# A change to a kernel

A Trainium2 kernel in Tile for eight cores. Each change is traced through the code before it is run; then its result is given, and at the end why.

## The inputs

From the reference program:

~~~python
kernel_name = 'mk_conv_seq_d1_conv_nchw256_22ac59'
~~~

The reference program's inputs, by name, type and shape, before any split over the cores:

~~~text
x: bfloat16 [8, 256, 56, 56]
L0_conv_xq_w: bfloat16 [512, 128]
L0_conv_xq_b: bfloat16 [512]
L0_conv_xk_w: bfloat16 [512, 128]
L0_conv_xk_b: bfloat16 [512]
L0_conv_xv_w: bfloat16 [512, 128]
L0_conv_xv_b: bfloat16 [512]
L0_conv_xp_w: bfloat16 [128, 512]
L0_conv_xp_b: bfloat16 [128]
L0_conv_rel_x: bfloat16 [4, 3136]
L0_conv_yq_w: bfloat16 [512, 128]
L0_conv_yq_b: bfloat16 [512]
L0_conv_yk_w: bfloat16 [512, 128]
L0_conv_yk_b: bfloat16 [512]
L0_conv_yv_w: bfloat16 [512, 128]
L0_conv_yv_b: bfloat16 [512]
L0_conv_yp_w: bfloat16 [128, 512]
L0_conv_yp_b: bfloat16 [128]
L0_conv_rel_y: bfloat16 [4, 3136]
L0_conv_cp_w: bfloat16 [256, 256]
L0_conv_cp_b: bfloat16 [256]
L0_conv_m1_w: bfloat16 [512, 256]
L0_conv_m1_b: bfloat16 [512]
L0_conv_m2_w: bfloat16 [256, 512]
L0_conv_m2_b: bfloat16 [256]
L0_conv_ls1: bfloat16 [256, 1, 1]
L0_conv_ls2: bfloat16 [256, 1, 1]
~~~

## The kernel

This version passes the check below. Lines that stand in the diff are not repeated here, as marked.

~~~python
from contextlib import ExitStack
from concourse import bass, mybir
from concourse.libnrt import get_dma_mask_from_physical, logical_to_physical_core_id, PhysicalAddress
BF = mybir.dt.bfloat16
F32 = mybir.dt.float32
I32 = mybir.dt.int32
AF = mybir.ActivationFunctionType
ALU = mybir.AluOpType
AX = mybir.AxisListType
ET = mybir.EngineType
L = 56
ROWS = (0, 4, 1, 5, 2, 6, 3, 7)
NP = L * L
NPAD = 64 * L
G = 7
RG = 8
C = RG * L
SCALE = 128 ** -0.5
S_LO = 4.3e-18
# ... lines 20 to 25 stand in the diff
    nc = tc.nc
    out = outs[0]
    P = "L0_conv_"
    w = {k[len(P):]: v for k, v in ins.items() if k.startswith(P)}
    x = ins["x"]
    with ExitStack() as es:
        cp = es.enter_context(tc.sbuf_pool(name="const", bufs=1))
        fb = es.enter_context(tc.sbuf_pool(name="exact", bufs=1))
        st = es.enter_context(tc.sbuf_pool(name="stage", bufs=2))
# ... lines 35 to 44 stand in the diff
            wts[b] = cp.tile([128, 4, 4, 128], BF, name=f"wts{b}")
            wq[b] = wts[b][:, 0, :, :]
            wk[b] = wts[b][:, 1, :, :]
            wv[b] = wts[b][:, 2, :, :]
            wpT[b] = wts[b][:, 3, :, :]
            relt[b] = cp.tile([128, 4, L], BF, name=f"rel{b}")
            xs[b] = cp.tile([128, NPAD], BF, name=f"xs{b}")
        brow = cp.tile([32, 128], BF, name="brow")
        qrow = cp.tile([8, 128], BF, name="qrow")
        ROW = {}
        bias_dmas = {"yq_b": (qrow[0:4, :], w["yq_b"][:].rearrange("(n p) -> n p", p=128)), "xq_b": (qrow[4:8, :], w["xq_b"][:].rearrange("(n p) -> n p", p=128))}
        r0 = 0
        for nm, n in (("yv_b", 4), ("xv_b", 4), ("yp_b", 1), ("xp_b", 1), ("cp_b", 2), ("m1_b", 4), ("m2_b", 2), ("ls1", 2), ("ls2", 2)):
            ROW[nm] = r0
            src = w[nm]
            src = src[:, 0, 0] if nm.startswith("ls") else src[:]
            bias_dmas[nm] = (brow[r0:r0 + n, :], src.rearrange("(n p) -> n p", p=128))
            r0 += n
        NB = r0
        def bload(eng, nm):
            o, s = bias_dmas[nm]
            eng.dma_start(out=o, in_=s)
        def wload(eng, t, nm):
            eng.dma_start(out=t[:], in_=w[nm][:, :].rearrange("(n d) c -> d n c", d=128))
        def xload(eng, b, lo, hi):
            h0 = 0 if b == "x" else 128
            eng.dma_start(out=xs[b][:, lo * L:hi * L], in_=x[0, h0:h0 + 128, lo:hi, :].rearrange("c h w -> c (h w)"))
        def relload(eng, b):
            for half in range(2):
                ap = bass.AP(tensor=w[f"rel_{b}"], offset=0, ap=[[1, L], [NP, 4], [1, L]])
                eng.dma_start(out=relt[b][half * 64:half * 64 + L, :, :], in_=ap)
        wload(nc.sync, wq["y"], "yq_w")
        wload(nc.scalar, wk["y"], "yk_w")
# ... lines 78 to 102 stand in the diff
        flip = cp.tile([128, 128], BF, name="flip")
        nc.gpsimd.memset(flip[:], 0.0)
        for lo in (0, 64):
            nc.gpsimd.affine_select(out=flip[:, lo:lo + 64], in_=flip[:, lo:lo + 64], compare_op=ALU.not_equal, fill=1.0, base=-55 - lo, pattern=[[1, 64]], channel_multiplier=1)
        nc.gpsimd.memset(xs["y"][:, NP:NPAD], 0.0)
        nc.gpsimd.memset(xs["x"][:, NP:NP + 64], 0.0)
        expB = {b: cp.tile([128, 4, L], BF, name=f"expB{b}") for b in ("y", "x")}
        nc.gpsimd.memset(expB["y"][:], 0.0)
        ones32 = cp.tile([128, 32], BF, name="ones32")
        nc.gpsimd.memset(ones32[:], 0.0)
        nc.gpsimd.memset(ones32[0:64, 0:16], 1.0)
        nc.gpsimd.memset(ones32[64:128, 16:32], 1.0)
        sel = cp.tile([128, 2, 2, 64], BF, name="sel")
        nc.gpsimd.memset(sel[:], 0.0)
        for lo in (0, 64):
            nc.gpsimd.affine_select(out=sel[lo:lo + 64], in_=sel[lo:lo + 64], compare_op=ALU.not_equal, fill=1.0, base=0, pattern=[[-32, 2], [-16, 2], [0, 64]], channel_multiplier=1)
        nc.gpsimd.memset(expB["x"][:], 0.0)
        ones1 = cp.tile([128, 1], BF, name="ones1")
# ... lines 121 to 126 stand in the diff
        }
        def xw(b, r):
            if b == "x":
                return xs["x"][:, r * L:r * L + 64]
            return xrows["y"][:, r, 0:64]
        bT = cp.tile([128, 32], F32, name="bT")
        bTb = cp.tile([128, 32], BF, name="bTb")
        qTb = cp.tile([128, 8], BF, name="qTb")
        def bcol(nm, i=0):
            return bT[:, ROW[nm] + i:ROW[nm] + i + 1]
        A, u, W2, pbv = {}, {}, {}, {}
        for b in ("y", "x"):
            A[b] = cp.tile([128, 4, 128], BF, name=f"A{b}")
# ... lines 140 to 297 stand in the diff
                for b in ("y", "x"):
                    gs = [g for bb, g in groups if bb == b]
                    if gs:
                        exact(b, gs)
# ... lines 302 to 311 stand in the diff
            lo, hi = gs[0] * RG, (gs[-1] + 1) * RG
            arows = a["x"][:].rearrange("c (r p) -> c r p", p=L) if b == "x" else a["y"][:].rearrange("c (p r) -> c r p", r=L)
            with tc.For_i(lo, hi) as i:
                xd = xrows[b][:, bass.ds(i, 1), 0:L]
                xr = fb.tile([128, L], BF, name="xr")
                XP = fb.tile([128, 4, 14], BF, name="fXP")
                Q = fb.tile([128, 4, L], BF, name="fQ")
                Y = fb.tile([128, 4, L], BF, name="fY")
                Lb = fb.tile([64, 4, L], F32, name="Lb")
                mx = fb.tile([64, 4], F32, name="mx")
                sm = fb.tile([64, 4], F32, name="sm")
                Pb = fb.tile([64, 4, L], BF, name="Pb")
                PT = fb.tile([64, 4, L], BF, name="PT")
# ... lines 325 to 335 stand in the diff
                nc.vector.tensor_reduce(out=mx[0:L], in_=Lb[0:L], op=ALU.max, axis=AX.X)
                nc.vector.tensor_tensor(out=Lb[0:L], in0=Lb[0:L], in1=mx[0:L].unsqueeze(2).broadcast_to([L, 4, L]), op=ALU.subtract)
                nc.scalar.activation(Lb[0:L], Lb[0:L], AF.Exp)
# ... lines 339 to 460 stand in the diff
~~~

## The check

Each version is built for the chip and then run in the instruction-level simulator with its race detector on. The run must end, and the outputs must be finite and agree with the reference within bounds. A version can fail by a data race, a semaphore race, a deadlock, NaN or inf, wrong values, a read of memory that it has not written, or a refusal by the build. The simulator fills memory that was never written with NaN and refuses most reads of bytes that still belong to an earlier tile. Tile gives a tile its slot at its first write; tiles of one tag take their slots in the order in which the code first writes them, while other ready work may be reordered; a deadlock over slots is found when the kernel is built.

## Change 1, to the kernel above

~~~diff
--- before.py
+++ after.py
@@ -20,6 +20,41 @@
 SAFE_HI = 2.0e16
 BIAS_HI = 20.0
 NWARM = 48
+PAIRS = 3
+SINGLES = 2
+GUARDS = ((0, 1, 2), (3, 4, 5, 6))
+PE_BCAST = (12, 13)
+ORDER = """
+Am:y/0/3 Ae:y/0/-1 pad:y0/0/-1 QA:0/0/4 qT/0/0 QA:1/0/1 qe/0/-1 Um:y/0/2 QB:0/0/3 pad:y1/0/-1 QC:0/0/0 Ue:y/0/-1 qa:0/1/-1 qa:1/0/-1 QC:1/0/2 QC:2/0/1
+qc:0/0/-1 qb:0/1/-1 qc:1/1/-1 QB:1/0/4 qb:1/0/-1 Bm:y/0/3 L:0/0/0 Be:y/0/-1 ex:0/0/-1 qc:2/0/-1 QA:2/0/4 QC:3/0/2 QB:2/0/3 qa:2/0/-1 QB:3/0/1
+qb:3/1/-1 E2:0/0/-1 L:1/0/0 ex:1/0/-1 E2:1/0/-1 qc:3/0/-1 qb:2/0/-1 Am:x/0/4 QB:4/0/2 QC:4/0/1 Ae:x/0/-1 qb:4/0/-1 QA:3/0/3 qa:3/0/-1 qc:4/0/-1
+L:2/0/0 ex:2/0/-1 QB:5/0/4 QA:4/0/2 QA:5/0/3 qb:5/0/-1 L:3/0/1 qa:5/0/-1 qa:4/1/-1 ex:3/0/-1 S:0/0/4 S:1/0/0 cl:0/0/-1 QC:5/0/2 cl:1/0/-1 E2:2/0/-1
+E2:3/0/-1 QB:6/0/3 qc:5/0/-1 ln:0/0/-1 rx:0/0/-1 L:4/0/1 ln:1/0/-1 qb:6/0/-1 QA:6/0/4 ex:4/0/-1 QC:6/0/0 QC:7/0/2 qc:6/0/-1 Um:x/0/3 qa:6/0/-1 L:5/0/1
+Ue:x/0/-1 qc:7/0/-1 rx:1/0/-1 QB:7/0/4 ex:5/0/-1 QC:8/0/0 qc:8/0/-1 qb:7/1/-1 QA:7/0/3 L:6/0/1 S:2/0/4 cl:2/0/-1 E2:4/0/-1 ex:6/0/-1 pad:x0/0/-1
+qa:7/1/-1 QC:9/0/2 qc:9/1/-1 Wm:y0/0/0 Wm:y1/0/1 ln:2/0/-1 QB:8/0/4 Wa:y0/0/-1 QB:9/0/3 Bm:x/0/2 en:0/1/-1 rx:2/0/-1 en:1/1/-1 Wa:y1/0/-1 Be:x/0/-1
+qb:9/0/-1 qb:8/0/-1 Wb:y1/0/-1 S:3/0/3 S:4/0/2 Wb:y0/0/-1 bT/0/4 cl:3/0/-1 ln:3/0/-1 V1:0/0/1 v1:0/0/-1 cl:4/0/-1 V0:0/0/0 E2:5/1/-1 L:7/0/2 v0:0/1/-1
+QA:8/0/3 ex:7/0/-1 QC:10/0/1 rx:3/0/-1 be/0/-1 V0:1/0/0 qc:10/0/-1 V1:1/0/2 ln:4/0/-1 PJ:0/0/4 qa:8/0/-1 v0:1/1/-1 Pm:y/0/3 rx:4/0/-1 E2:6/0/-1
+v1:1/0/-1 L:8/0/1 Pe:y/0/-1 XP:0/0/-1 QC:11/0/0 ex:8/0/-1 QA:9/0/3 QA:10/0/2 en:2/0/-1 qc:11/0/-1 V1:2/0/1 qa:9/0/-1 cols/0/-1 qa:10/0/-1 S:5/0/3
+S:6/0/0 pe:0/0/-1 v1:2/0/-1 V0:2/0/2 cl:6/0/-1 QA:11/0/4 cl:5/0/-1 QB:10/0/0 E2:7/1/-1 ln:6/0/-1 xb:0/0/-1 QB:11/0/3 v0:2/0/-1 PJ:1/0/1 XP:1/0/-1
+ln:5/0/-1 qa:11/1/-1 en:3/0/-1 PJ:2/0/4 rx:5/0/-1 XP:2/0/-1 pe:1/0/-1 rx:6/0/-1 qb:10/1/-1 E2:8/1/-1 V0:3/0/2 XP:3/0/-1 V1:3/0/1 qb:11/0/-1 v0:3/0/-1
+L:9/0/0 ex:9/0/-1 pe:2/0/-1 QA:12/0/3 v1:3/0/-1 QC:12/0/2 qa:12/1/-1 en:4/1/-1 S:7/0/4 L:10/0/0 ex:10/0/-1 qc:12/0/-1 V1:4/0/1 cl:7/0/-1 V0:4/0/2
+ln:7/0/-1 S:8/0/3 QC:13/0/0 v0:4/0/-1 PJ:3/0/4 E2:9/0/-1 v1:4/1/-1 cl:8/0/-1 rx:7/0/-1 ck:x/0/-1 XP:4/0/-1 qc:13/1/-1 en:5/0/-1 S:9/0/1 cl:9/0/-1
+ln:8/0/-1 L:11/0/2 ln:9/0/-1 en:6/0/-1 rx:8/0/-1 V0:5/0/1 E2:10/0/-1 ex:11/0/-1 Wm:x0/0/0 PJ:4/0/3 pe:3/0/-1 XP:5/0/-1 rx:9/0/-1 V1:5/0/2 v0:5/0/-1
+Wa:x0/0/-1 Wb:x0/1/-1 V1:6/0/0 S:10/0/4 v1:5/0/-1 pe:4/0/-1 cl:10/0/-1 V0:6/0/1 ck:y/0/-1 QB:12/0/3 v1:6/0/-1 Pm:x/0/4 Pe:x/0/-1 qb:12/0/-1 Wm:x1/0/2
+PJ:5/0/4 pad:x1/0/-1 v0:6/0/-1 en:7/0/-1 V1:7/0/0 V0:7/0/1 F1:0/0/-1 ln:10/0/-1 Wa:x1/0/-1 Wb:x1/1/-1 rx:10/0/-1 PJ:6/0/3 XP:6/0/-1 en:8/0/-1 L:12/0/2
+v1:7/0/-1 V0:8/0/0 pe:5/0/-1 v0:7/0/-1 V1:8/0/1 ex:12/0/-1 en:9/0/-1 E2:11/0/-1 PJ:7/0/4 XP:7/0/-1 pe:6/0/-1 v0:8/0/-1 v1:8/1/-1 E2:12/0/-1 V0:9/0/2
+v0:9/0/-1 S:11/0/3 cl:11/0/-1 pe:7/0/-1 V1:9/0/0 PJ:8/0/1 v1:9/0/-1 XP:8/1/-1 pe:8/0/-1 QA:13/0/3 F2:0/0/2 PJ:9/0/4 en:10/0/-1 qa:13/0/-1 ln:11/0/-1
+F3:0/0/-1 rx:11/0/-1 S:12/0/0 V1:10/0/1 V0:10/0/2 XP:9/0/-1 pe:9/0/-1 IF:0/0/-1 v1:10/0/-1 cl:12/0/-1 QB:13/0/3 v0:10/1/-1 CP:0/0/0 qb:13/1/-1
+L:13/0/1 xb:1/0/-1 ln:12/0/-1 ce:0/0/-1 CP:1/0/2 ce:1/0/-1 MA:0/0/0 rx:12/0/-1 ex:13/0/-1 gA:0/0/-1 MB:0/0/1 E2:13/1/-1 MB:1/0/2 xb:2/1/-1 nb:0/1/-1
+gB:0/0/-1 XP:10/1/-1 CP:2/0/0 gB:1/0/-1 xb:3/0/-1 M2:0/0/1 MA:1/0/2 ce:2/0/-1 MA:2/0/0 oe:0/0/-1 gA:1/0/-1 en:11/0/-1 S:13/0/4 V0:11/0/1 gA:2/0/-1
+nb:1/0/-1 sn:0/0/-1 v0:11/0/-1 R:12/0/2 en:12/0/-1 XP:11/0/-1 nb:2/0/-1 PJ:10/0/3 V1:11/0/0 V1:12/0/2 cl:13/0/-1 ln:13/0/-1 rx:13/0/-1 M2:1/0/1
+v1:11/1/-1 v1:12/1/-1 xb:4/0/-1 MB:2/0/0 PJ:11/0/4 oe:1/0/-1 gB:2/0/-1 pe:10/0/-1 pe:11/0/-1 sn:1/0/-1 R:13/0/2 en:13/0/-1 V0:12/0/1 v0:12/0/-1
+M2:2/0/0 XP:12/0/-1 F1:1/0/-1 V0:13/0/1 v0:13/1/-1 V1:13/0/2 PJ:12/0/3 pe:12/0/-1 v1:13/0/-1 F2:1/0/4 F3:1/0/-1 XP:13/0/-1 PJ:13/0/1 pe:13/0/-1
+st:0/0/-1 st:1/0/-1 IF:1/0/-1 oe:2/0/-1 CP:3/0/2 ce:3/0/-1 CP:4/0/1 MB:3/0/0 xb:5/0/-1 MA:3/0/2 nb:3/1/-1 ce:4/0/-1 MA:4/0/1 gB:3/0/-1 gA:3/0/-1
+gA:4/0/-1 M2:3/0/0 oe:3/0/-1 xb:6/0/-1 MB:4/0/2 nb:4/1/-1 CP:5/0/1 sn:2/0/-1 CP:6/0/0 ce:5/0/-1 nb:5/0/-1 gB:4/0/-1 M2:4/0/2 ce:6/0/-1 MA:5/0/1
+oe:4/0/-1 gA:5/0/-1 MB:5/0/0 gB:5/0/-1 nb:6/1/-1 MB:6/0/2 gB:6/0/-1 MA:6/0/1 gA:6/0/-1 M2:5/0/0 sn:3/0/-1 sn:4/0/-1 oe:5/0/-1 sn:5/0/-1 M2:6/0/2
+oe:6/0/-1 sn:6/0/-1 st:2/0/-1 st:3/0/-1 st:4/0/-1 st:5/0/-1 st:6/0/-1
+"""
 def input_shard_spec():
     return {"x": (("core_a", "core_b", "hbm"), None, None, None)}
 def kernel(tc, ins, outs):
@@ -35,10 +70,17 @@
         ps = es.enter_context(tc.psum_pool(name="ps", bufs=1))
         rp = es.enter_context(tc.sbuf_pool(name="recv", bufs=1))
         recv = [rp.tile([128, 7, 2, C], BF, name=f"recv{g}") for g in range(G)]
-        def one(dt=F32):
-            return ps.tile([128, 2048 // mybir.dt.size(dt)], dt, name="one", tag="one", bufs=2)
-        def big():
-            return ps.tile([128, 2, 512], F32, name="big", tag="big", bufs=3)
+        def one(slot, dt=F32):
+            n = 2048 // mybir.dt.size(dt)
+            if slot < PAIRS:
+                return ps.tile([128, 2 * n], dt, name="pair", tag=f"P{slot}", bufs=1)[:, 0:n]
+            return ps.tile([128, n], dt, name="sing", tag=f"S{slot}", bufs=1)[:]
+        def two(slot):
+            return ps.tile([128, 2, 512], F32, name="pair", tag=f"P{slot}", bufs=1)
+        fbn = [0]
+        def fone(dt=F32):
+            fbn[0] ^= 1
+            return one(PAIRS + fbn[0], dt)
         wq, wk, wv, wpT, relt, xs = {}, {}, {}, {}, {}, {}
         wts = {}
         for b in ("y", "x"):
@@ -78,25 +120,19 @@
         xload(nc.sync, "y", 0, 28)
         xload(nc.scalar, "y", 28, 56)
         bload(nc.sync, "yq_b")
+        relload(nc.sync, "y")
         bload(nc.sync, "xq_b")
-        relload(nc.sync, "y")
         nc.scalar.preload_act_table_set("natural_log_exp_and_others")
         wload(nc.sync, wv["y"], "yv_w")
-        for nm in ("yv_b", "xv_b", "yp_b", "xp_b", "cp_b", "m1_b", "m2_b", "ls1", "ls2"):
-            bload(nc.sync, nm)
         wload(nc.sync, wq["x"], "xq_w")
         wload(nc.sync, wk["x"], "xk_w")
-        nc.sync.dma_start_transpose(wpT["y"][:], w["yp_w"][:, :])
         xload(nc.sync, "x", 0, 56)
-        relload(nc.sync, "x")
-        wload(nc.sync, wv["x"], "xv_w")
         cpT = cp.tile([128, 2, 256], BF, name="cpT")
         m1T = cp.tile([128, 2, 512], BF, name="m1T")
         m2T = cp.tile([128, 4, 256], BF, name="m2T")
-        nc.sync.dma_start_transpose(wpT["x"][:], w["xp_w"][:, :])
-        nc.sync.dma_start_transpose(cpT[:], w["cp_w"][:, :])
-        nc.sync.dma_start_transpose(m1T[:], w["m1_w"][:, :])
-        nc.sync.dma_start_transpose(m2T[:], w["m2_w"][:, :])
+        nc.sync.dma_start_transpose(wpT["y"][:], w["yp_w"][:, :])
+        for nm in ("yv_b", "xv_b", "yp_b", "xp_b", "cp_b", "m1_b", "m2_b", "ls1", "ls2"):
+            bload(nc.sync, nm)
         ident = cp.tile([128, 128], BF, name="ident")
         nc.gpsimd.memset(ident[:], 0.0)
         nc.gpsimd.affine_select(out=ident[:], in_=ident[:], compare_op=ALU.not_equal, fill=1.0, base=0, pattern=[[-1, 128]], channel_multiplier=1)
@@ -121,6 +157,10 @@
         nc.gpsimd.memset(ones1[:], 1.0)
         vals = cp.tile([128, 4 * G + 2], F32, name="vals")
         nc.vector.memset(vals[:], 0.0)
+        XTf = {"x": cp.tile([128, 4 * G, 128], BF, name="XTfx"), "y": recv[4][:].rearrange("p a m c -> p (a m c)")[:, 0:4 * G * 128].rearrange("p (m c) -> p m c", c=128)}
+        padt = {b: recv[5 + i][:].rearrange("p a m c -> p (a m c)")[:, 0:NPAD].rearrange("c (r p) -> c r p", p=64) for i, b in enumerate(("y", "x"))}
+        for b in ("y", "x"):
+            nc.gpsimd.memset(padt[b][:, :, L:64], 0.0)
         xrows = {
             "x": xs["x"][:].rearrange("c (r p) -> c r p", p=L),
             "y": xs["y"][:].rearrange("c (p r) -> c r p", r=L),
@@ -140,158 +180,280 @@
             u[b] = cp.tile([128, 4], F32, name=f"u{b}")
             W2[b] = cp.tile([128, 4, 4, 128], BF, name=f"W2{b}")
             pbv[b] = cp.tile([128, 4], BF, name=f"pbv{b}")
-        def prep_qb():
-            pt = one(BF)
-            nc.tensor.transpose(pt[:, 0:8], qrow[:, :], ident[0:8, 0:8])
-            nc.vector.tensor_copy(qTb[:], pt[:, 0:8])
-        def prep_bias():
-            pt = one(BF)
-            nc.tensor.transpose(pt[:, 0:NB], brow[0:NB, :], ident[0:NB, 0:NB])
-            nc.vector.tensor_copy(bT[:, 0:NB], pt[:, 0:NB])
-            nc.vector.tensor_copy(bTb[:, 0:NB], pt[:, 0:NB])
-        def prep_A(b):
-            p0 = one()
+        tl, run = {}, {}
+        cur = {"tab": "E"}
+        BR = ("y", "x")
+        def table(nm):
+            if cur["tab"] != nm:
+                cur["tab"] = nm
+                nc.scalar.preload_act_table_set("natural_log_exp_and_others" if nm == "E" else "gelu_and_others")
+        def task(f):
+            run[f.__name__[2:]] = f
+            return f
+        @task
+        def t_qT(i, alt, sl):
+            tl["qT"] = one(sl, BF)
+            nc.tensor.transpose(tl["qT"][:, 0:8], qrow[:, :], ident[0:8, 0:8])
+        @task
+        def t_qe(i, alt, sl):
+            nc.vector.tensor_copy(qTb[:], tl["qT"][:, 0:8])
+        @task
+        def t_bT(i, alt, sl):
+            tl["bT"] = one(sl, BF)
+            nc.tensor.transpose(tl["bT"][:, 0:NB], brow[0:NB, :], ident[0:NB, 0:NB])
+        @task
+        def t_be(i, alt, sl):
+            nc.vector.tensor_copy(bT[:, 0:NB], tl["bT"][:, 0:NB])
+            nc.vector.tensor_copy(bTb[:, 0:NB], tl["bT"][:, 0:NB])
+        @task
+        def t_Am(b, alt, sl):
+            p = tl["A" + b] = one(sl)
             for n in range(4):
-                nc.tensor.matmul(p0[:, n * 128:(n + 1) * 128], wq[b][:, n, :], wk[b][:, n, :], start=True, stop=True)
-            nc.scalar.activation(A[b][:].rearrange("p n c -> p (n c)"), p0[:], AF.Copy, scale=SCALE)
-        def prep_u(b):
-            p1 = one()
+                nc.tensor.matmul(p[:, n * 128:(n + 1) * 128], wq[b][:, n, :], wk[b][:, n, :], start=True, stop=True)
+        @task
+        def t_Ae(b, alt, sl):
+            nc.scalar.activation(A[b][:].rearrange("p n c -> p (n c)"), tl["A" + b], AF.Copy, scale=SCALE)
+        @task
+        def t_Um(b, alt, sl):
+            p = tl["U" + b] = one(sl)
+            o = 0 if b == "y" else 4
             for n in range(4):
-                nc.tensor.matmul(p1[:, n:n + 1], wk[b][:, n, :], qTb[:, (0 if b == "y" else 4) + n:(0 if b == "y" else 4) + n + 1], start=True, stop=True)
-            nc.vector.tensor_scalar(u[b][:], p1[:, 0:4], SCALE, None, ALU.mult)
-        def prep_B(b):
-            p4 = one()
+                nc.tensor.matmul(p[:, n:n + 1], wk[b][:, n, :], qTb[:, o + n:o + n + 1], start=True, stop=True)
+        @task
+        def t_Ue(b, alt, sl):
+            nc.vector.tensor_scalar(u[b][:], tl["U" + b][:, 0:4], SCALE, None, ALU.mult)
+        @task
+        def t_Bm(b, alt, sl):
+            p = tl["B" + b] = one(sl)
             for lo in (0, 64):
-                nc.tensor.matmul(p4[lo:lo + 64, 0:4 * L], flip[lo:lo + L, lo:lo + 64], relt[b][lo:lo + L, :, :].rearrange("p a b -> p (a b)"), start=True, stop=True)
+                nc.tensor.matmul(p[lo:lo + 64, 0:4 * L], flip[lo:lo + L, lo:lo + 64], relt[b][lo:lo + L, :, :].rearrange("p a b -> p (a b)"), start=True, stop=True)
+        @task
+        def t_Be(b, alt, sl):
+            table("E")
             for lo in (0, 64):
-                nc.scalar.activation(expB[b][lo:lo + L, :, :].rearrange("p a b -> p (a b)"), p4[lo:lo + L, 0:4 * L], AF.Exp)
-        def prep_chk(b):
-            sq = st.tile([128, 4 * L], F32, name="lnS")
+                nc.scalar.activation(expB[b][lo:lo + L, :, :].rearrange("p a b -> p (a b)"), tl["B" + b][lo:lo + L, 0:4 * L], AF.Exp)
+        @task
+        def t_ck(b, alt, sl):
+            sq = st.tile([128, 4 * L], F32, name="Sc")
             rv = relt[b][0:L, :, :].rearrange("p a b -> p (a b)")
-            c = 4 * G + (0 if b == "y" else 1)
+            c = 0 if b == "y" else 1
             nc.vector.tensor_tensor(out=sq[0:L, :], in0=rv, in1=rv, op=ALU.mult)
             nc.vector.tensor_scalar(sq[0:L, :], sq[0:L, :], SAFE_HI / BIAS_HI ** 2, None, ALU.mult, ALU.max, accum_out=vals[0:L, c:c + 1])
-        def prep_W2(b, h):
-            p2 = big()
+        @task
+        def t_Wm(i, alt, sl):
+            b, h = i[0], int(i[1])
+            p = tl["W" + i] = two(sl)
             for n2 in range(2):
-                nc.tensor.matmul(p2[:, n2, :], wv[b][:, 2 * h + n2, :], wpT[b][:].rearrange("p k c -> p (k c)"), start=True, stop=True)
-            for n2 in range(2):
-                (nc.scalar.copy if n2 else nc.vector.tensor_copy)(W2[b][:, 2 * h + n2, :, :].rearrange("p k c -> p (k c)"), p2[:, n2, :])
-        def prep_pbv(b):
-            p3 = one()
+                nc.tensor.matmul(p[:, n2, :], wv[b][:, 2 * h + n2, :], wpT[b][:].rearrange("p k c -> p (k c)"), start=True, stop=True)
+        def wevac(i, n2, act):
+            b, h = i[0], int(i[1])
+            (nc.scalar.copy if act else nc.vector.tensor_copy)(W2[b][:, 2 * h + n2, :, :].rearrange("p k c -> p (k c)"), tl["W" + i][:, n2, :])
+        @task
+        def t_Wa(i, alt, sl):
+            wevac(i, 0, alt == 1)
+        @task
+        def t_Wb(i, alt, sl):
+            wevac(i, 1, alt == 0)
+        @task
+        def t_Pm(b, alt, sl):
+            p = tl["P" + b] = one(sl)
             for k in range(4):
-                nc.tensor.matmul(p3[:, 0:4], wpT[b][:, k, :], bTb[:, ROW[f"{b}v_b"]:ROW[f"{b}v_b"] + 4], start=(k == 0), stop=(k == 3))
-            nc.vector.tensor_scalar(pbv[b][:], p3[:, 0:4], bcol(f"{b}p_b"), None, ALU.add)
+                nc.tensor.matmul(p[:, 0:4], wpT[b][:, k, :], bTb[:, ROW[f"{b}v_b"]:ROW[f"{b}v_b"] + 4], start=(k == 0), stop=(k == 3))
+        @task
+        def t_Pe(b, alt, sl):
+            nc.vector.tensor_scalar(pbv[b][:], tl["P" + b][:, 0:4], bcol(f"{b}p_b"), None, ALU.add)
+        @task
+        def t_pad(i, alt, sl):
+            b, h = i[0], int(i[1])
+            e = nc.vector if alt == 1 else nc.gpsimd
+            g0, g1 = (0, 3) if h == 0 else (3, G)
+            for s in range(2):
+                dst = padt[b].rearrange("c (m s) p -> c m s p", s=2)[:, g0 * 4:g1 * 4, s, 0:L].rearrange("c (g q) p -> c g q p", q=4)
+                src = xrows[b][:, :, 0:L].rearrange("c (g s q) p -> c g s q p", s=2, q=4) if b == "y" else xs["x"][:, 0:NP].rearrange("c (g s q p) -> c g s q p", s=2, q=4, p=L)
+                e.tensor_copy(dst, src[:, g0:g1, s, :, :])
+            nc.sync.dma_start_transpose(XTf[b][:, g0 * 4:g1 * 4, :], padt[b].rearrange("c r p -> c (r p)")[:, g0 * 512:g1 * 512])
+            if i == "y1":
+                relload(nc.sync, "x")
+                wload(nc.sync, wv["x"], "xv_w")
+                nc.sync.dma_start_transpose(wpT["x"][:], w["xp_w"][:, :])
         cb = cp.tile([128, 2], F32, name="cb")
         b2 = cp.tile([128, 2], F32, name="b2")
-        def prep_cols():
+        @task
+        def t_cols(i, alt, sl):
             nc.gpsimd.tensor_tensor(out=cb[:], in0=bT[:, ROW["cp_b"]:ROW["cp_b"] + 2], in1=bT[:, ROW["ls1"]:ROW["ls1"] + 2], op=ALU.mult)
             nc.gpsimd.tensor_tensor(out=b2[:], in0=bT[:, ROW["m2_b"]:ROW["m2_b"] + 2], in1=bT[:, ROW["ls2"]:ROW["ls2"] + 2], op=ALU.mult)
         a = {b: cp.tile([128, NP], BF, name=f"a{b}") for b in ("y", "x")}
         seq = [("y", g) for g in range(G)] + [("x", g) for g in range(G)]
         T = len(seq)
-        Scs = {}
-        Qs, XTs, E2s, Rs, Ens, Ys, XPs = {}, {}, {}, {}, {}, {}, {}
-        def s_Q(t):
+        Scs, Qs, Es, E2s, Rs, Rbs, Ens, Ys, XPs = {}, {}, {}, {}, {}, {}, {}, {}, {}
+        def rows_of(t):
             b, g = seq[t]
-            Q = Qs[t] = st.tile([128, 4, C], BF, name="Q", bufs=3)
-            xr = xrows[b][:, g * RG:(g + 1) * RG, 0:L]
-            def mm(p, n):
-                nc.tensor.matmul(p.rearrange("c (r q) -> c r q", q=L), A[b][:, n, :], xr, start=True, stop=True)
-            p = one()
-            mm(p[:, 0:C], 0)
-            nc.scalar.activation(Q[:, 0, :], p[:, 0:C], AF.Identity, bias=u[b][:, 0:1])
-            p = big()
+            return b, xrows[b][:, g * RG:(g + 1) * RG, 0:L]
+        def getq(t):
+            if t not in Qs:
+                Qs[t] = st.tile([128, 4, C], BF, name="Q", bufs=3)
+            return Qs[t]
+        def qmm(p, t, n):
+            b, xr = rows_of(t)
+            nc.tensor.matmul(p.rearrange("c (r q) -> c r q", q=L), A[b][:, n, :], xr, start=True, stop=True)
+        def qev(t, n, p, act):
+            b = seq[t][0]
+            if act:
+                nc.scalar.activation(getq(t)[:, n, :], p, AF.Identity, bias=u[b][:, n:n + 1])
+            else:
+                nc.vector.tensor_scalar(getq(t)[:, n, :], p, u[b][:, n:n + 1], None, ALU.add)
+        @task
+        def t_QA(t, alt, sl):
+            p = tl[f"QA{t}"] = one(sl)
+            qmm(p[:, 0:C], t, 0)
+        @task
+        def t_qa(t, alt, sl):
+            qev(t, 0, tl[f"QA{t}"][:, 0:C], alt == 0)
+        @task
+        def t_QB(t, alt, sl):
+            p = tl[f"QB{t}"] = one(sl)
+            qmm(p[:, 0:C], t, 1)
+        @task
+        def t_qb(t, alt, sl):
+            qev(t, 1, tl[f"QB{t}"][:, 0:C], alt == 1)
+        @task
+        def t_QC(t, alt, sl):
+            p = tl[f"QC{t}"] = two(sl)
             for n2 in range(2):
-                mm(p[:, n2, 0:C], 2 + n2)
-            nc.vector.tensor_tensor(out=Q[:, 2:4, :], in0=p[:, :, 0:C], in1=u[b][:, 2:4].unsqueeze(2).broadcast_to([128, 2, C]), op=ALU.add)
-            p = big()
-            mm(p[:, 0, 0:C], 1)
-            nc.vector.tensor_scalar(Q[:, 1, :], p[:, 0, 0:C], u[b][:, 1:2], None, ALU.add)
-        def s_L(t):
+                qmm(p[:, n2, 0:C], t, 2 + n2)
+        @task
+        def t_qc(t, alt, sl):
+            p = tl[f"QC{t}"]
+            if alt == 1:
+                for n2 in range(2):
+                    qev(t, 2 + n2, p[:, n2, 0:C], True)
+            else:
+                nc.vector.tensor_tensor(out=getq(t)[:, 2:4, :], in0=p[:, :, 0:C], in1=u[seq[t][0]][:, 2:4].unsqueeze(2).broadcast_to([128, 2, C]), op=ALU.add)
+        @task
+        def t_L(t, alt, sl):
             b, g = seq[t]
-            Q = Qs.pop(t)
-            lp = big()
+            Q = Qs[t]
+            lp = tl[f"L{t}"] = two(sl)
             for r in ROWS:
                 lo, q = 64 * (r // 4), r % 4
                 oap = lp[lo:lo + 64, q // 2, (q % 2) * 224:(q % 2) * 224 + 224].rearrange("p (a i) -> p a i", a=4)
                 nc.tensor.matmul(oap, xw(b, g * RG + r), Q[:, :, r * L:(r + 1) * L], start=True, stop=True)
-            pt = one(BF)
-            for r in ROWS:
-                lo, q = 64 * (r // 4), r % 4
-                nc.tensor.transpose(pt[lo:lo + 64, q * 128:(q + 1) * 128], xw(b, g * RG + r), ident[:])
-            E = st.tile([128, 4, 4, L], BF, name="E")
-            E2 = E2s[t] = st.tile([128, 4, 4, L], BF, name="E2", bufs=4)
-            XT = XTs[t] = st.tile([128, 4, 128], BF, name="XT", bufs=5)
-            nc.scalar.activation(E[:].rearrange("p (a q) n i -> p a (q n i)", a=2), lp[:, :, 0:448], AF.Exp)
-            nc.vector.tensor_copy(XT[:].rearrange("p a b -> p (a b)"), pt[:, 0:512])
-            nc.gpsimd.tensor_tensor(out=E2[:], in0=E[:], in1=expB[b][:, None, :, :].broadcast_to([128, 4, 4, L]), op=ALU.mult)
-        def s_X(t):
-            b, g = seq[t]
+        @task
+        def t_ex(t, alt, sl):
+            table("E")
+            E = Es[t] = st.tile([128, 4, 4, L], BF, name="E")
+            nc.scalar.activation(E[:].rearrange("p (a q) n i -> p a (q n i)", a=2), tl[f"L{t}"][:, :, 0:448], AF.Exp)
+        @task
+        def t_E2(t, alt, sl):
+            E2 = E2s[t] = st.tile([128, 4, 4, L], BF, name="E2", bufs=5)
+            (nc.vector if alt == 1 else nc.gpsimd).tensor_tensor(out=E2[:], in0=Es[t][:], in1=expB[seq[t][0]][:, None, :, :].broadcast_to([128, 4, 4, L]), op=ALU.mult)
+        @task
+        def t_XP(t, alt, sl):
+            b, xr = rows_of(t)
             XP = XPs[t] = st.tile([128, RG, 4, 14], BF, name="XP", bufs=2)
-            nc.gpsimd.tensor_tensor(out=XP[:], in0=xrows[b][:, g * RG:(g + 1) * RG, 0:L].rearrange("c r (n i) -> c r n i", n=4), in1=pbv[b][:, None, :, None].broadcast_to([128, RG, 4, 14]), op=ALU.add)
-        def s_S(t):
+            (nc.vector if alt == 1 else nc.gpsimd).tensor_tensor(out=XP[:], in0=xr.rearrange("c r (n i) -> c r n i", n=4), in1=pbv[b][:, None, :, None].broadcast_to([128, RG, 4, 14]), op=ALU.add)
+        @task
+        def t_S(t, alt, sl):
             Ef = E2s[t][:].rearrange("p r a i -> p (r a i)")
-            sp = one()
+            sp = tl[f"S{t}"] = one(sl)
             for q in range(4):
                 nc.tensor.matmul(sp[32 * q:32 * q + 32, 0:224], ones32[:], Ef[:, q * 224:(q + 1) * 224], start=True, stop=True, tile_position=(0, 32 * q))
-            Sc = st.tile([128, 224], F32, name="Sc")
-            Scs[t] = Sc
-            nc.vector.tensor_scalar(Sc[:], sp[:, 0:224], S_LO, None, ALU.max, ALU.max, accum_out=vals[:, 2 * t:2 * t + 1])
-        def s_N(t):
-            Sc = Scs.pop(t)
-            lnS = st.tile([128, 224], F32, name="lnS")
-            R = Rs[t] = st.tile([128, 224], BF, name="R", bufs=3)
-            nc.scalar.activation(lnS[:], Sc[:], AF.Ln)
-            nc.scalar.activation(R[:], lnS[:], AF.Exp, scale=-1.0, accum_out=vals[:, 2 * t + 1:2 * t + 2])
-        def s_R(t):
-            R = Rs.pop(t)
-            E2 = E2s.pop(t)
-            rb = big()
+        @task
+        def t_cl(t, alt, sl):
+            Sc = Scs[t] = st.tile([128, 224], F32, name="Sc")
+            nc.vector.tensor_scalar(Sc[:], tl[f"S{t}"][:, 0:224], S_LO, None, ALU.max, ALU.max, accum_out=vals[:, 2 * t + 2:2 * t + 3])
+        @task
+        def t_ln(t, alt, sl):
+            table("E")
+            nc.scalar.activation(Scs[t][:], Scs[t][:], AF.Ln)
+        @task
+        def t_rx(t, alt, sl):
+            table("E")
+            R = Rs[t] = st.tile([128, 224], BF, name="R", bufs=2)
+            nc.scalar.activation(R[:], Scs[t][:], AF.Exp, scale=-1.0, accum_out=vals[:, 2 * t + 3:2 * t + 4])
+            if t not in PE_BCAST:
+                bounce = nc.dram_tensor(f"rows{t}", [2, 896], BF)
+                Rb = Rbs[t] = st.tile([128, 896], BF, name="Rb", bufs=3)
+                for s in range(2):
+                    nc.sync.dma_start(out=bounce[s, :].rearrange("(q f) -> q f", q=4), in_=R[16 * s:128:32, :])
+                for s in range(2):
+                    nc.sync.dma_start(out=Rb[64 * s:64 * s + 64, :], in_=bounce[s:s + 1, :].broadcast_to([64, 896]))
+            if t == 0:
+                nc.sync.dma_start_transpose(cpT[:], w["cp_w"][:, :])
+            if t == 1:
+                nc.sync.dma_start_transpose(m1T[:], w["m1_w"][:, :])
+                nc.sync.dma_start_transpose(m2T[:], w["m2_w"][:, :])
+        @task
+        def t_R(t, alt, sl):
+            R = Rs[t]
+            rb = tl[f"R{t}"] = two(sl)
             for v in range(2):
                 for h in range(2):
                     nc.tensor.matmul(rb[:, h, v * 224:(v + 1) * 224], sel[64 * h:64 * h + 64, v, :, :].rearrange("p a b -> p (a b)"), R[64 * h:64 * h + 64, :], start=True, stop=True)
+        @task
+        def t_en(t, alt, sl):
             En = Ens[t] = st.tile([128, 4, 4, L], BF, name="En")
-            nc.vector.tensor_tensor(out=En[:].rearrange("p (a q) n i -> p a (q n i)", a=2), in0=rb[:, :, 0:448], in1=E2[:].rearrange("p (a q) n i -> p a (q n i)", a=2), op=ALU.mult)
-        def s_V(t):
-            XT, En = XTs.pop(t), Ens.pop(t)
-            Y = Ys[t] = st.tile([128, RG, 4, L], BF, name="Y")
-            for hh in range(2):
-                yp = big()
-                for q2 in range(2):
-                    q = 2 * hh + q2
-                    for s in range(2):
-                        lo = 64 * s
-                        nc.tensor.matmul(yp[:, s, q2 * 224:(q2 + 1) * 224], XT[lo:lo + 64, q, :], En[lo:lo + 64, q, :, :].rearrange("p n i -> p (n i)"), start=True, stop=True)
-                nc.scalar.copy(Y[:].rearrange("c (s q) n i -> c s (q n i)", s=2)[:, :, hh * 448:hh * 448 + 448], yp[:, :, 0:448])
-        def proj(b, Y):
-            op = one()
-            opv = op[:, 0:C].rearrange("c (r q) -> c r q", q=L)
-            for n in range(4):
-                for k in range(4):
-                    nc.tensor.matmul(opv[:, :, n * 14:(n + 1) * 14], W2[b][:, n, k, :], Y[:, :, n, k::4], start=(k == 0), stop=(k == 3))
-            return opv
+            if t in PE_BCAST:
+                nc.vector.tensor_tensor(out=En[:].rearrange("p (a q) n i -> p a (q n i)", a=2), in0=tl[f"R{t}"][:, :, 0:448], in1=E2s[t][:].rearrange("p (a q) n i -> p a (q n i)", a=2), op=ALU.mult)
+            else:
+                (nc.gpsimd if alt == 1 else nc.vector).tensor_tensor(out=En[:].rearrange("p q n i -> p (q n i)"), in0=E2s[t][:].rearrange("p q n i -> p (q n i)"), in1=Rbs[t][:], op=ALU.mult)
+        def vmm(t, hh, sl):
+            b, g = seq[t]
+            yp = tl[f"V{hh}{t}"] = two(sl)
+            for q2 in range(2):
+                q = 2 * hh + q2
+                for s in range(2):
+                    lo = 64 * s
+                    nc.tensor.matmul(yp[:, s, q2 * 224:(q2 + 1) * 224], XTf[b][lo:lo + 64, g * 4 + q, :], Ens[t][lo:lo + 64, q, :, :].rearrange("p n i -> p (n i)"), start=True, stop=True)
+        def vev(t, hh, alt):
+            if t not in Ys:
+                Ys[t] = st.tile([128, RG, 4, L], BF, name="Y")
+            (nc.vector.tensor_copy if alt == 1 else nc.scalar.copy)(Ys[t][:].rearrange("c (s q) n i -> c s (q n i)", s=2)[:, :, hh * 448:hh * 448 + 448], tl[f"V{hh}{t}"][:, :, 0:448])
+        @task
+        def t_V0(t, alt, sl):
+            vmm(t, 0, sl)
+        @task
+        def t_V1(t, alt, sl):
+            vmm(t, 1, sl)
+        @task
+        def t_v0(t, alt, sl):
+            vev(t, 0, alt)
+        @task
+        def t_v1(t, alt, sl):
+            vev(t, 1, alt)
         def aview(b, g):
             if b == "x":
                 return a["x"][:].rearrange("c (r p) -> c r p", p=L)[:, g * RG:(g + 1) * RG, :]
             return a["y"][:].rearrange("c (p r) -> c r p", r=L)[:, g * RG:(g + 1) * RG, :]
-        def s_P(t):
+        @task
+        def t_PJ(t, alt, sl):
+            b = seq[t][0]
+            opv = tl[f"PJ{t}"] = one(sl)[:, 0:C].rearrange("c (r q) -> c r q", q=L)
+            for n in range(4):
+                for k in range(4):
+                    nc.tensor.matmul(opv[:, :, n * 14:(n + 1) * 14], W2[b][:, n, k, :], Ys[t][:, :, n, k::4], start=(k == 0), stop=(k == 3))
+        @task
+        def t_pe(t, alt, sl):
             b, g = seq[t]
-            opv = proj(b, Ys.pop(t))
-            XP = XPs.pop(t)
-            nc.vector.tensor_tensor(out=aview(b, g), in0=opv, in1=XP[:].rearrange("c r n i -> c r (n i)"), op=ALU.add)
-        def flag(lo, hi):
-            n = hi - lo
-            okv = st.tile([128, n], F32, name="okv", bufs=1)
-            okc = st.tile([128, 1], F32, name="okc", bufs=1)
-            okb = st.tile([128, 1], BF, name="okb", bufs=1)
-            nok = st.tile([1, 1], I32, name="nok", bufs=1)
+            nc.vector.tensor_tensor(out=aview(b, g), in0=tl[f"PJ{t}"], in1=XPs[t][:].rearrange("c r n i -> c r (n i)"), op=ALU.add)
+        noks = {}
+        @task
+        def t_F1(i, alt, sl):
+            lo = 0 if i == 0 else 2 + 2 * (G + GUARDS[i][0])
+            hi = 2 + 2 * (G + GUARDS[i][-1] + 1)
+            okv = st.tile([128, hi - lo], F32, name=f"okv{i}", bufs=1)
+            okc = st.tile([128, 1], F32, name=f"okc{i}", bufs=1)
+            okb = tl[f"okb{i}"] = st.tile([128, 1], BF, name=f"okb{i}", bufs=1)
             nc.vector.tensor_scalar(okv[:], vals[:, lo:hi], SAFE_HI, None, ALU.is_lt, ALU.min, accum_out=okc[:])
             nc.vector.tensor_copy(okb[:], okc[:])
-            pf = one()
-            nc.tensor.matmul(pf[0:1, 0:1], okb[:], ones1[:], start=True, stop=True)
-            nc.vector.tensor_copy(nok[:], pf[0:1, 0:1])
-            return nok
+        @task
+        def t_F2(i, alt, sl):
+            tl[f"F{i}"] = one(sl)
+            nc.tensor.matmul(tl[f"F{i}"][0:1, 0:1], tl[f"okb{i}"][:], ones1[:], start=True, stop=True)
+        @task
+        def t_F3(i, alt, sl):
+            noks[i] = st.tile([1, 1], I32, name=f"nok{i}", bufs=1)
+            nc.vector.tensor_copy(noks[i][:], tl[f"F{i}"][0:1, 0:1])
         def guard(nok, groups):
             v = nc.values_load(nok[0:1, 0:1], engines=(ET.PE, ET.Activation, ET.DVE, ET.Pool, ET.SP), min_val=0, max_val=128)
             with tc.If(v < 128):
@@ -302,10 +464,10 @@
         def exact(b, gs):
             bT56 = fb.tile([64, 4, L], BF, name="bT56")
             bN = fb.tile([64, 4, L], F32, name="bN")
-            p = one()
+            p = fone()
             nc.tensor.matmul(p[0:64, 0:4 * L], flip[0:L, 0:64], relt[b][0:L, :, :].rearrange("p a b -> p (a b)"), start=True, stop=True)
             nc.vector.tensor_copy(bT56[:].rearrange("p a b -> p (a b)"), p[0:64, 0:4 * L])
-            p = one()
+            p = fone()
             for n in range(4):
                 nc.tensor.matmul(p[0:L, n * L:(n + 1) * L], bT56[0:L, n, :], ident[0:L, 0:L], start=True, stop=True)
             nc.vector.tensor_copy(bN[0:L, :, :].rearrange("p a b -> p (a b)"), p[0:L, 0:4 * L])
@@ -325,11 +487,11 @@
                 xt = fb.tile([64, 128], BF, name="xt")
                 nc.vector.tensor_copy(xr[:].unsqueeze(1), xd)
                 nc.vector.tensor_tensor(out=XP[:], in0=xr[:].rearrange("c (n i) -> c n i", n=4), in1=pbv[b][:].unsqueeze(2).broadcast_to([128, 4, 14]), op=ALU.add)
-                p = one()
+                p = fone()
                 for n in range(4):
                     nc.tensor.matmul(p[:, n * L:(n + 1) * L], A[b][:, n, :], xr[:], start=True, stop=True)
                 nc.vector.tensor_tensor(out=Q[:], in0=p[:, 0:4 * L].rearrange("c (n q) -> c n q", n=4), in1=u[b][:].unsqueeze(2).broadcast_to([128, 4, L]), op=ALU.add)
-                p = one()
+                p = fone()
                 for n in range(4):
                     nc.tensor.matmul(p[0:L, n * L:(n + 1) * L], Q[:, n, :], xr[:], start=True, stop=True)
                 nc.vector.tensor_tensor(out=Lb[0:L], in0=p[0:L, 0:4 * L].rearrange("p (a b) -> p a b", a=4), in1=bN[0:L], op=ALU.add)
@@ -339,122 +501,124 @@
                 nc.vector.tensor_reduce(out=sm[0:L], in_=Lb[0:L], op=ALU.add, axis=AX.X)
                 nc.vector.reciprocal(sm[0:L], sm[0:L])
                 nc.vector.tensor_tensor(out=Pb[0:L], in0=Lb[0:L], in1=sm[0:L].unsqueeze(2).broadcast_to([L, 4, L]), op=ALU.mult)
-                p = one(BF)
+                p = fone(BF)
                 for n in range(4):
                     nc.tensor.transpose(p[0:L, n * L:(n + 1) * L], Pb[0:L, n, :], ident[0:L, 0:L])
                 nc.tensor.transpose(p[0:L, 256:384], xr[:], ident[:])
                 nc.vector.tensor_copy(PT[0:L].rearrange("p a b -> p (a b)"), p[0:L, 0:4 * L])
                 nc.vector.tensor_copy(xt[0:L], p[0:L, 256:384])
-                p = one()
+                p = fone()
                 nc.tensor.matmul(p[:, 0:4 * L], xt[0:L, :], PT[0:L].rearrange("p a b -> p (a b)"), start=True, stop=True)
                 nc.vector.tensor_copy(Y[:].rearrange("c n i -> c (n i)"), p[:, 0:4 * L])
-                p = one()
+                p = fone()
                 for n in range(4):
                     for k in range(4):
                         nc.tensor.matmul(p[:, n * 14:(n + 1) * 14], W2[b][:, n, k, :], Y[:, n, k::4], start=(k == 0), stop=(k == 3))
                 nc.vector.tensor_tensor(out=arows[:, bass.ds(i, 1), :], in0=p[:, 0:L].unsqueeze(1), in1=XP[:].rearrange("c n i -> c (n i)").unsqueeze(1), op=ALU.add)
         outv = out[:, :, :, :].rearrange("b (m p) h w -> p b m (h w)", p=128)
-        nets, nbs, hids = {}, {}, {}
-        def m_cp(g):
-            sl = slice(g * C, (g + 1) * C)
-            net = nets[g] = st.tile([128, 2, C], BF, name="net", bufs=2)
-            xb = st.tile([128, 2, C], BF, name="xb", bufs=2)
-            nb = nbs[g] = st.tile([128, 2, C], BF, name="nb", bufs=2)
+        nets, xbs, nbs, hids, os_ = {}, {}, {}, {}, {}
+        def addcol(o, i_, col, alt):
             for m in range(2):
-                nc.gpsimd.tensor_tensor(out=xb[:, m, :], in0=xs["x" if m == 0 else "y"][:, sl], in1=cb[:, m:m + 1].broadcast_to([128, C]), op=ALU.add)
-            p = big()
+                if alt == 1:
+                    nc.vector.tensor_scalar(o[:, m, :], i_[m], col[:, m:m + 1], None, ALU.add)
+                else:
+                    nc.gpsimd.tensor_tensor(out=o[:, m, :], in0=i_[m], in1=col[:, m:m + 1].broadcast_to([128, C]), op=ALU.add)
+        @task
+        def t_xb(g, alt, sl):
+            xbs[g] = st.tile([128, 2, C], BF, name="xb", bufs=2)
+            addcol(xbs[g], [xs[b][:, g * C:(g + 1) * C] for b in ("x", "y")], cb, alt)
+        @task
+        def t_CP(g, alt, sl):
+            p = tl[f"CP{g}"] = two(sl)
             for m in range(2):
                 for k, b in enumerate(("x", "y")):
-                    nc.tensor.matmul(p[:, m, 0:C], cpT[:, k, m * 128:(m + 1) * 128], a[b][:, sl], start=(k == 0), stop=(k == 1))
+                    nc.tensor.matmul(p[:, m, 0:C], cpT[:, k, m * 128:(m + 1) * 128], a[b][:, g * C:(g + 1) * C], start=(k == 0), stop=(k == 1))
+        @task
+        def t_ce(g, alt, sl):
+            net = nets[g] = st.tile([128, 2, C], BF, name="net", bufs=2)
             for m in range(2):
-                nc.vector.scalar_tensor_tensor(net[:, m, :], p[:, m, 0:C], bcol("ls1", m), xb[:, m, :], ALU.mult, ALU.add)
-            for m in range(2):
-                nc.gpsimd.tensor_tensor(out=nb[:, m, :], in0=net[:, m, :], in1=b2[:, m:m + 1].broadcast_to([128, C]), op=ALU.add)
-        def m_1(g):
-            net = nets.pop(g)
-            hid = hids[g] = st.tile([128, 4, C], BF, name="hid")
-            for h in range(2):
-                p = big()
-                for m2 in range(2):
-                    m = 2 * h + m2
-                    for k in range(2):
-                        nc.tensor.matmul(p[:, m2, 0:C], m1T[:, k, m * 128:(m + 1) * 128], net[:, k, :], start=(k == 0), stop=(k == 1))
-                for m2 in range(2):
-                    m = 2 * h + m2
-                    nc.scalar.activation(hid[:, m, :], p[:, m2, 0:C], AF.Gelu, bias=bcol("m1_b", m))
-        def m_2(g, tcc):
-            sl = slice(g * C, (g + 1) * C)
-            nb, hid = nbs.pop(g), hids.pop(g)
-            o = st.tile([128, 2, C], BF, name="o")
-            p = big()
+                nc.vector.scalar_tensor_tensor(net[:, m, :], tl[f"CP{g}"][:, m, 0:C], bcol("ls1", m), xbs[g][:, m, :], ALU.mult, ALU.add)
+        @task
+        def t_nb(g, alt, sl):
+            nbs[g] = st.tile([128, 2, C], BF, name="nb", bufs=2)
+            addcol(nbs[g], [nets[g][:, m, :] for m in range(2)], b2, alt)
+        def m1mm(g, h, sl):
+            p = tl[f"M{h}{g}"] = two(sl)
+            for m2 in range(2):
+                m = 2 * h + m2
+                for k in range(2):
+                    nc.tensor.matmul(p[:, m2, 0:C], m1T[:, k, m * 128:(m + 1) * 128], nets[g][:, k, :], start=(k == 0), stop=(k == 1))
+        def m1ev(g, h):
+            table("G")
+            if g not in hids:
+                hids[g] = wts[BR[g % 2]][:].rearrange("p a n c -> p (a n c)")[:, 0:4 * C].rearrange("p (m c) -> p m c", m=4)
+            for m2 in range(2):
+                m = 2 * h + m2
+                nc.scalar.activation(hids[g][:, m, :], tl[f"M{h}{g}"][:, m2, 0:C], AF.Gelu, bias=bcol("m1_b", m))
+        @task
+        def t_MA(g, alt, sl):
+            m1mm(g, 0, sl)
+        @task
+        def t_MB(g, alt, sl):
+            m1mm(g, 1, sl)
+        @task
+        def t_gA(g, alt, sl):
+            m1ev(g, 0)
+        @task
+        def t_gB(g, alt, sl):
+            m1ev(g, 1)
+        @task
+        def t_M2(g, alt, sl):
+            p = tl[f"M2{g}"] = two(sl)
             for m in range(2):
                 for k in range(4):
-                    nc.tensor.matmul(p[:, m, 0:C], m2T[:, k, m * 128:(m + 1) * 128], hid[:, k, :], start=(k == 0), stop=(k == 3))
+                    nc.tensor.matmul(p[:, m, 0:C], m2T[:, k, m * 128:(m + 1) * 128], hids[g][:, k, :], start=(k == 0), stop=(k == 3))
+        @task
+        def t_oe(g, alt, sl):
+            o = os_[g] = st.tile([128, 2, C], BF, name="o")
             for m in range(2):
-                nc.vector.scalar_tensor_tensor(o[:, m, :], p[:, m, 0:C], bcol("ls2", m), nb[:, m, :], ALU.mult, ALU.add)
-            for arm in tc.SwitchCoreId([ET.Pool, ET.SP]):
+                nc.vector.scalar_tensor_tensor(o[:, m, :], tl[f"M2{g}"][:, m, 0:C], bcol("ls2", m), nbs[g][:, m, :], ALU.mult, ALU.add)
+        def arms(engines):
+            for arm in tc.SwitchCoreId(engines):
                 r = arm.logical % 8
                 base = arm.logical - r
-                phys = [logical_to_physical_core_id(base + k, arm.node_id_4) for k in range(8)]
+                yield arm, r, [logical_to_physical_core_id(base + k, arm.node_id_4) for k in range(8)]
+        @task
+        def t_sn(g, alt, sl):
+            tcc = cur["tcc"]
+            for arm, r, phys in arms([ET.Pool]):
                 if r == 0:
-                    nc.sync.dma_start(out=outv[:, 0, :, sl], in_=o[:])
-                    n = sum(bin(get_dma_mask_from_physical(phys[k], phys[0])).count("1") for k in range(1, 8))
                     if g == 0:
                         tcc.wait_entry_barrier(synchronizes=[])
+                else:
+                    pa = PhysicalAddress.from_phys(phys[0], node_id=arm.node_id_4)
+                    tcc.remote_dma(recv[g][:, r - 1, :, :], os_[g][:], remote_sem=tcc.sems[g], pid=pa.pnc, routing_id=pa.rid, dma_engine_mask=get_dma_mask_from_physical(phys[r], phys[0]))
+        @task
+        def t_st(g, alt, sl):
+            tcc = cur["tcc"]
+            cols = slice(g * C, (g + 1) * C)
+            for arm, r, phys in arms([ET.Pool, ET.SP]):
+                if r == 0:
+                    nc.sync.dma_start(out=outv[:, 0, :, cols], in_=os_[g][:])
+                    n = sum(bin(get_dma_mask_from_physical(phys[k], phys[0])).count("1") for k in range(1, 8))
                     tcc.wait_inc(tcc.sems[g], n, acquire=[recv[g][:]])
                     for m in range(2):
-                        nc.sync.dma_start(out=outv[:, 1:8, m, sl], in_=recv[g][:, :, m, :])
-                else:
-                    pa = PhysicalAddress.from_phys(phys[0], node_id=arm.node_id_4)
-                    tcc.remote_dma(recv[g][:, r - 1, :, :], o[:], remote_sem=tcc.sems[g], pid=pa.pnc, routing_id=pa.rid, dma_engine_mask=get_dma_mask_from_physical(phys[r], phys[0]))
-        post = {
-            0: [lambda: prep_W2("y", 0), lambda: prep_chk("y")],
-            1: [lambda: prep_W2("y", 1), prep_bias, lambda: prep_pbv("y")],
-            2: [lambda: prep_A("x"), lambda: prep_u("x")],
-            3: [prep_cols],
-            4: [lambda: prep_B("x"), lambda: prep_chk("x")],
-            5: [lambda: prep_W2("x", 0)],
-            6: [lambda: prep_W2("x", 1)],
-            7: [lambda: prep_pbv("x")],
-        }
-        ok = lambda t: 0 <= t < T
+                        nc.sync.dma_start(out=outv[:, 1:8, m, cols], in_=recv[g][:, :, m, :])
         with ExitStack() as es2:
-            es2.enter_context(tc.manual_schedule(engines={ET.PE, ET.DVE, ET.Activation, ET.Pool}))
-            wrm = big()
+            es2.enter_context(tc.manual_schedule(engines={ET.PE, ET.DVE, ET.Activation, ET.Pool, ET.SP}))
+            @task
+            def t_IF(i, alt, sl):
+                table("E")
+                groups = [("x", g) for g in GUARDS[i]]
+                if i == 0:
+                    groups = [("y", g) for g in range(G)] + groups
+                guard(noks[i], groups)
+                if i == 0:
+                    cur["tcc"] = es2.enter_context(tc.collective(replica_groups=[list(range(8))], shared_outs=[t[:] for t in recv], sems=G))
+            wrm = two(0)
             for i in range(NWARM):
                 nc.tensor.matmul(wrm[:, i % 2, 0:128], ident[:], ident[:], start=True, stop=True)
-            prep_A("y")
-            prep_qb()
-            prep_u("y")
-            s_Q(0)
-            prep_B("y")
-            s_Q(1)
-            for t in range(T + 5):
-                if ok(t):
-                    s_L(t)
-                if ok(t - 1):
-                    s_S(t - 1)
-                if ok(t - 3):
-                    s_V(t - 3)
-                    s_X(t - 3)
-                if ok(t - 2):
-                    s_R(t - 2)
-                if ok(t - 4):
-                    s_P(t - 4)
-                if ok(t + 2):
-                    s_Q(t + 2)
-                if ok(t - 1):
-                    s_N(t - 1)
-                for f in post.get(t, ()):
-                    f()
-            guard(flag(0, 4 * G + 2), seq)
-            tcc = es2.enter_context(tc.collective(replica_groups=[list(range(8))], shared_outs=[t[:] for t in recv], sems=G))
-            nc.scalar.preload_act_table_set("gelu_and_others")
-            m_cp(0)
-            for g in range(G):
-                if g + 1 < G:
-                    m_cp(g + 1)
-                m_1(g)
-                if g >= 1:
-                    m_2(g - 1, tcc)
-            m_2(G - 1, tcc)
+            for tok in ORDER.split():
+                nm, alt, sl = tok.split("/")
+                kind, _, idx = nm.partition(":")
+                run[kind](int(idx) if idx.isdigit() else idx, int(alt), int(sl))
~~~

### Trace

1. Hunks in the diff's order.
 - Header: `PAIRS`, `GUARDS`, `PE_BCAST` and the `ORDER` string.
 - PSUM: tags `one`/`big` become P0–P2 (two banks each) and S3, S4 (one bank each), all `bufs=1`, 8 banks in total.
 - Loads: `relt["x"]`, `wv["x"]`, `wpT["x"]`, `cpT`, `m1T`, `m2T` move into tasks.
 - `XTf["y"]` and `padt` become views of `recv[4]`, `recv[5]`, `recv[6]`. `XTf["x"]` is a new 7168-byte tile.
 - Stages become tasks. R goes through DRAM `rows{t}` into `Rb` (`bufs=3`), except for t=12 and 13.
 - The guard splits in two (`F1`..`F3`, `IF`), and `fone` serves `exact`.
 - The MLP becomes tasks; `hids` are views of `wts`; sending (`sn`) and storing (`st`) separate.
 - The driver runs `ORDER` under `manual_schedule`, now with SP included.

2. SBUF space, in bytes with 32-byte padding. recv is 7×12544 = 87808. The const pool is 61568, `XTfx` included. The stage pool is 58560: Q 10752, E 3584, E2 8960, XP 1792, Sc 1792, R 896, Rb 5376, En 3584, Y 7168, net/xb/nb/o 14336, flags 320. The exact pool is about 4608. The sum is 212544. The Trainium skill's SBUF page leaves about 208 KiB per partition, so it fits by a few hundred bytes as far as printed tiles show.

3. Transposed rows. `padt` has 56 rows of 64, and the copy puts row g·8+s·4+q at m=g·4+q, half s. The transpose gives `XTf[64s+p, g*4+q, c]`, and `vmm` reads `XTf[b][lo:lo+64, g*4+q, :]` with lo=64s. These match. Columns 56..63 are zeroed by `memset(padt[b][:, :, L:64], 0.0)`.

4. Could a peer write `recv[4]` while it still holds `XTf["y"]`? The last y readers, `V1:6` and `V0:6`, and `pad:x1` all stand before `IF:0`, where `tc.collective(... shared_outs=...)` is entered. Program order is right. How the ready signal depends on these accesses is not printed.

5. Reciprocal broadcast. `R[16*s:128:32, :]` takes partitions 0,32,64,96 or 16,48,80,112. With `ones32`, these hold the sums of half s for q=0..3. `Rb[64s..]` is then q-major with 224 per q, the layout of E2. The RAW through `rows{t}` is between two DMAs on SP; the skill's DMA page says a shared queue does not order them, so Tile's tracking of the DRAM tensor must. The tracking of a raw DRAM tensor is not shown.

6. PSUM slots, opening. `Am:y`→S3, freed by `Ae:y`. QA0→S4, qT→P0, QA1→P1. `qe` frees P0, Um:y→P2, QB0→S3, QC0→P0. `Ue`, `qa:0`, `qa:1` free P2, S4, P1. QC1→P2, QC2→P1. Every reuse follows its evacuation.

7. PSUM slots, middle. S8→S3, PJ3→S4, S9→P1. `cl:8`, `cl:9` free S3 and P1; V0:5→P1; L11→P2, freed by `ex:11`. PJ4 takes S3, since PJ3 holds S4 until `pe:3`. At `IF:0`, S3 was freed by `qa:13` and S4 by `pe:9`, so `fone` has both. At `IF:1`, `pe:12` and `F3:1` have freed them. The PSUM order holds.

8. Guard columns. `cl` writes 2t+2 and `rx` 2t+3, up to column 29 of 30. F1:0 covers 0..21, t≤9, after `rx:9` and both `ck`. F1:1 covers 22..29, after `rx:13`. `CP:2` needs x group 2 (t=9), covered by `IF:0`; `CP:3` follows `IF:1`. Correct.

9. SBUF rings. Q (3): `qb:3` follows `L:0`, `qc:13` follows `L:10`. E2 (5): `E2:13` follows `S:8` and `en:8`. XP (2): `XP:10` follows `pe:8`. Y (2): `v0:9` follows `PJ:7`. Sc (2): `cl:9` comes before `rx:8`, while Sc8 is live. The intervening `ck:x` tile takes Sc7's slot after `rx:7` and is finished on DVE, so a free pool gives that slot to Sc9. net, xb and nb: `ce:2` follows `MB:0` and `nb:0`; `nb:2` follows `oe:0`.

10. Are `hids` safe in `wts`? Group 2 reuses `wts["y"]`; `gA:2` stands after `M2:0`. The last weight reads, `Wm:x1` and `Pm:x`, are long past. `exact` uses `A`, `u`, `W2`, `pbv`. Sound.

11. The output ring. `o = os_[g] = st.tile([128, 2, C], BF, name="o")` gives no `bufs`, and the pool is `tc.sbuf_pool(name="stage", bufs=2)`: two slots. Readers of `os_[g]` are `sn` (`tcc.remote_dma(recv[g][:, r - 1, :, :], os_[g][:], ...`) and `st` (`nc.sync.dma_start(out=outv[:, 0, :, cols], in_=os_[g][:])`). Both arms are traced in one program, so both count as accessors.
 - g=0,1: `oe:0`, `oe:1` take the two slots. `sn:0`, `sn:1`, `st:0`, `st:1` all stand before `oe:2`.
 - g=2,3: `oe:2`, `oe:3` take the freed slots.
 - g=4: `oe:4` needs o2 or o3 released. `sn:2` stands before it, but `st:2` and `st:3` stand at the very end, after `sn:6`.

12. Can `st:2` be moved ahead? `manual_schedule` names PE, DVE, Activation, Pool and SP, so the order holds. `st:2` uses `arms([ET.Pool, ET.SP])` and follows `sn:6` on Pool. `sn:6` reads o6, which `oe:6` writes on DVE after `oe:4`. So `oe:4` waits for the release of o2, that for `st:2`, that for `sn:6`, that for `oe:6`, and that for `oe:4`. A cycle. With o2..o6 all live before `st:2`, five tiles want two slots.

13. Could the tile be taken without the wait? A slot is given at first write and freed only after all traced accessors; the read in `st:2` is one of them. No line shortens its life.

14. Weighing. The cycle on `o` is certain on every schedule and is found when the kernel is built, before any simulated DRAM race could show. The space sum is close but fits. The forecast is a refusal for deadlock over the slots of `o`, met at `oe:4`.

Verdict before the run: it deadlocks (chance of passing: 7 in 100).

### Result

The version deadlocked.

~~~text
concourse.bass_interp.DeadlockException: Deadlock detected!
Tile o_3847 (needed by I-3848, InstTensorScalarPtr from kernel.py::580) is waiting for a slot of tag 'o' (without tag= or offset=, a tile's tag is its name) of pool 'stage' (bufs=2); all of that tag's slots are held by o_3293, o_3349.
Tile pair_3862 (needed by I-3863, InstMatmult from kernel.py::550) is waiting for a slot of tag 'P2' of pool 'ps' (bufs=1); all of that tag's slots are held by pair_3830.
If the tiles on a line above must be live at the same time, raise bufs= for their tag or give some of them another tag.
Core 0, ins I-3849, InstTensorScalarPtr from kernel.py::580 deadlocked waiting for instruction I-3848, InstTensorScalarPtr from kernel.py::580 to start in instruction I-3849
Core 0, ins I-3860, InstTensorScalarPtr from kernel.py::523 deadlocked waiting for instruction I-3849, InstTensorScalarPtr from kernel.py::580 to start in instruction I-3860
Core 0, ins I-3861, InstTensorScalarPtr from kernel.py::523 deadlocked waiting for instruction I-3860, InstTensorScalarPtr from kernel.py::523 to start in instruction I-3861
Core 0, ins I-3864, InstMatmult from kernel.py::550 deadlocked waiting for instruction I-3863, InstMatmult from kernel.py::550 to start in instruction I-3864
Core 0, ins I-3865, InstMatmult from kernel.py::550 deadlocked waiting for instruction I-3864, InstMatmult from kernel.py::550 to start in instruction I-3865
Core 0, ins I-3867, InstActivation from kernel.py::557 deadlocked waiting for instruction I-3864, InstMatmult from kernel.py::550 to complete in instruction I-3867
Core 0, ins I-3867, InstActivation from kernel.py::557 deadlocked waiting for instruction I-3866, InstMatmult from kernel.py::550 to complete in instruction I-3867
Core 0, ins I-3868, InstActivation from kernel.py::557 deadlocked wa
~~~

## Trying a fix

Steps 11 and 12 found it: `o_3847`, first written by I-3848 (`oe:4`), waits for a slot of `o` (bufs=2) held by `o_3293` and `o_3349`, o2 and o3. The `P2` line follows, since `MB:6` waits for `oe:4`. The own-slice store must release `o` early; more slots exceed step 2's few hundred spare bytes.

~~~diff
--- before.py
+++ after.py
@@ -587,6 +587,7 @@
         def t_sn(g, alt, sl):
             tcc = cur["tcc"]
-            for arm, r, phys in arms([ET.Pool]):
+            for arm, r, phys in arms([ET.Pool, ET.SP]):
                 if r == 0:
+                    nc.sync.dma_start(out=outv[:, 0, :, g * C:(g + 1) * C], in_=os_[g][:])
                     if g == 0:
                         tcc.wait_entry_barrier(synchronizes=[])
@@ -600,5 +601,4 @@
             for arm, r, phys in arms([ET.Pool, ET.SP]):
                 if r == 0:
-                    nc.sync.dma_start(out=outv[:, 0, :, cols], in_=os_[g][:])
                     n = sum(bin(get_dma_mask_from_physical(phys[k], phys[0])).count("1") for k in range(1, 8))
                     tcc.wait_inc(tcc.sems[g], n, acquire=[recv[g][:]])
~~~

Every reader of `os_[g]` now stands in `sn:g`, and `sn:2`, `sn:3`, `sn:4` precede `oe:4`, `oe:5`, `oe:6`, so two slots suffice and no SBUF is added. The late `st` tasks read only `recv`. SP joins the send's switch, as in the version before the change. The main risk is a fault that the build stop hid: ordering through the DRAM tensors `rows{t}`, or the reuse of `recv` as scratch. Chance of passing: 70 in 100.

The patched version passed the check.

The check found no deadlock, race or wrong value in the patched version, which was not run on a chip. The patch cures the fault for the check. It gives up the late place of core 0's own-slice store and puts SP into the switch of every send; the late reads of `recv` stay. Moving the tokens `st:2`, `st:3` and `st:4` forward in `ORDER` is another place to mend, which no run tested.

## Why change 1 failed

The rule that decides is Tile's: a slot is released only after every traced access to its tile, in every arm. The order comes from the code. Before the change `m_2` took `o`, stored it and sent it in one call, so both readers of a group's tile stood ahead of the next group's first write, and two slots were enough.

On a chip. The build stops while the instructions are being ordered, so no program exists and nothing reaches a chip.

The trace in hindsight. Steps 11 and 12 decided it. Recounted, the space sum of step 2 is 212544 bytes, a few hundred under the about 208 KiB, and the columns of step 8 are 0..21 and 22..29. The patched version keeps the space, the `rows{t}` round trip of step 5 and the shared `recv` views of step 4 unchanged and passes, so under this check those doubts are settled. Steps 4 and 5 rested on dependency tracking that is not printed.

To carry over. When a hand-written order under `manual_schedule` moves a tile's last reader later, count, at each first write of that tag, the earlier tiles that still have an access, in any arm, which can run only after that write, through an engine's order or through data. These tiles and the new one together must not exceed `bufs`.
